# Graph neural network layers with edge messages, windowed segment sums, normalisation

A Trainium2 kernel in raw Bass, and a series of changes to it. Each change is traced through the code, then its result is given.

Each call of `edge_pass` walks slabs of edges; a trip of `staged` covers `Q` = 28 chunks, four slabs of seven, and the tensor, scalar and vector engines run their stages at fixed lags inside that trip. The tensor engine computes the hidden layer and the message products in PSUM, GpSimd gathers source rows into `got`, the vector engine adds them, and the scalar engine applies the relu. Scalar and vector engine then cut each message into three bf16 parts, which the tensor engine sums per node through one-hot matrices into `ps["win"]`, and `add_window` adds each window to `sums`. Semaphores that count one per chunk order most hand-overs, with `left(k, q)` guarding buffers that come in pairs. `both` pairs the windowed form with a general one that scans all node tiles.

## The inputs

The reference program's inputs, by name, type and shape:

~~~text
x: float32 [12500, 96]
src: int32 [412500]
dst: int32 [412500]
edge_attr_4: float32 [412500, 4]
edge_weight1: float32 [412500, 1]
L0_gnn_W_l0: float32 [1, 96]
L0_gnn_b_l0: float32 [96]
L0_gnn_W_l1: float32 [96, 96]
L0_gnn_b_l1: float32 [96]
L0_gnn_W00: float32 [96, 96]
L0_gnn_b00: float32 [96]
L0_gnn_W01: float32 [96, 96]
L0_gnn_b01: float32 [96]
L0_gnn_W10: float32 [96, 96]
L0_gnn_b10: float32 [96]
L0_gnn_W11: float32 [96, 96]
L0_gnn_b11: float32 [96]
L1_gnn_W_node: float32 [96, 96]
L1_gnn_b_node: float32 [96]
L1_gnn_g_node: float32 [96]
L1_gnn_beta_node: float32 [96]
L1_gnn_W_edge: float32 [4, 96]
L1_gnn_b_edge: float32 [96]
L1_gnn_g_edge: float32 [96]
L1_gnn_beta_edge: float32 [96]
L1_gnn_W_msg: float32 [288, 96]
L1_gnn_b_msg: float32 [96]
L1_gnn_g_msg: float32 [96]
L1_gnn_beta_msg: float32 [96]
~~~

## The kernel

This version passes the check below. Parts that the changes do not touch are left out, as marked.

~~~python
from contextlib import ExitStack
import concourse.bass as bass
from concourse import mybir
F32 = mybir.dt.float32
BF16 = mybir.dt.bfloat16
I32 = mybir.dt.int32
ALU = mybir.AluOpType
ACT = mybir.ActivationFunctionType
AX_X = mybir.AxisListType.X
P = 128
T = 26
W = 112
R = 32
CH = 4
CHUNKS = [(t, min(CH, T - t)) for t in range(0, T, CH)]
NC_ = len(CHUNKS)
V = 4
U = 2
LEAD = 2
Q = V * NC_
QH = U * NC_
NODE_TILES = 2
UN = 10
EPS = 1e-5
def slabs_of(edges):
    return -(-edges // (T * P * V)) * V
def inner_steps(n, npad, slabs):
    halves, step = slabs // U, NODE_TILES * P
    steps = min((n * (halves - 1) // halves - P) // step, npad // step, halves - 1)
    return max(steps // (V // U) * (V // U), 0)
GROUPS = [(0, (NC_ + 1) // 2 - 1), ((NC_ + 1) // 2, NC_ - 1)]
def group_tiles(g):
    first, last = GROUPS[g]
    return CHUNKS[first][0], sum(CHUNKS[last])
def need(eng, sem, count):
    if not isinstance(count, int) or count > 0:
        eng.wait_ge(sem, count)
def opening(k):
    return isinstance(k, int) and k == 0
# ... lines 40 to 50 left out
class Marks:
    def __init__(self, sem, *names):
        self.sem, self.names = sem, names
    def of(self, ins):
        ins.then_inc(self.sem, 1)
    def wait(self, eng, name, i):
        eng.wait_ge(self.sem, len(self.names) * i + self.names.index(name) + 1)
def staged(eng, iters, width, plan, ahead=None, start=None, side=()):
    parts = V // U
    half = width // parts
    def beside(k, late, q):
        h, at = q // half, q % half
        for place, stage in side:
            if late > 0 and place == at:
                stage((k - start) * parts + h)
            if (late > 1 or (late and h)) and place == at + half:
                stage((k - start) * parts + h - 1)
    def body(k, late):
        if ahead:
            ahead(k)
        for q in range(width):
            beside(k, late, q)
            for lag, stage in plan:
                if q >= lag:
                    stage(k, q - lag)
                elif not opening(k):
                    stage(k - 1, q - lag + width)
    phases(eng, iters, iters if start is None else start, body)
    for place, stage in side:
        if place >= half and start < iters:
            stage((iters - start) * parts - 1)
    for q in range(max(lag for lag, _ in plan)):
        for lag, stage in plan:
            if q < lag:
                stage(iters - 1, width + q - lag)
def chunk(q):
    t0, nt = CHUNKS[q % NC_]
    return q // NC_, q % NC_, t0, nt
def gnn_kernel(nc, a, out):
    NPAD, C = a["x_rows"].shape
    N = a["nodes"]
    E = a["edges"]
    S = slabs_of(E)
    ITERS = S // V
    STEP = NODE_TILES * P
    STEPS = NPAD // STEP
    TILES = NPAD // P
    EPAD = S * T * P
    C1 = C + 1
    D = a["ea_nat"].shape[0]
    KW = a["w_hid0"].shape[0]
    KE = a["w_hid1"].shape[0]
    HEADS = S * NC_
    COLS = EPAD // P
    PAIRS = V // U
    FIRST = ITERS - inner_steps(N, NPAD, S) // PAIRS
    PIECE = COLS // ITERS
    assert STEPS % UN == 0 and COLS % ITERS == 0 and S <= P and N < NPAD and C + R <= P
    ctx = ExitStack()
    with ctx:
        def sb(name, shape, dt=F32, where=ctx):
            return where.enter_context(nc.sbuf_tensor(name, shape, dt))
        stage = [0]
        def pools(where, **banks):
            stage[0] += 1
            return {n: [where.enter_context(nc.psum_tensor(f"ps{stage[0]}_{n}{i}", [P, 512], F32)) for i in range(k)]
                    for n, k in banks.items()}
        class Sems(dict):
            def __init__(self, where, block):
                self.block = block
                where.callback(self.clear)
            def __missing__(self, n):
                self[n] = nc.alloc_semaphore(f"{self.block}_{n}")
                return self[n]
            def clear(self):
                nc.clear_and_free_semaphores(list(self.values()))
                nc.all_engine_barrier()
# ... lines 128 to 162 left out
        h1_rows = nc.dram_tensor("h1_rows", (NPAD, C), F32, kind="Internal").ap()
        p_rows = nc.dram_tensor("p_rows", (NPAD, C), F32, kind="Internal").ap()
        q_rows = nc.dram_tensor("q_rows", (NPAD, C), F32, kind="Internal").ap()
        w_parts = nc.dram_tensor("w_parts", (4, EPAD), BF16, kind="Internal").ap()
        ea_parts = nc.dram_tensor("ea_parts", (3 * D + 1, EPAD), BF16, kind="Internal").ap()
        nf_rows = nc.dram_tensor("nf_rows", (NPAD, C), F32, kind="Internal").ap()
        w_hid0_rows = nc.dram_tensor("w_hid0_rows", (KW, C), BF16, kind="Internal").ap()
        near = nc.dram_tensor("near", (S, T * P), BF16, kind="Internal").ap()
        def chain(eng, sem):
            count = [0]
            def go(ins):
                count[0] += 1
                ins.then_inc(sem, 1)
                return count[0]
            def done():
                eng.wait_ge(sem, count[0])
# ... lines 179 to 186 left out
        with ExitStack() as st:
# ... lines 188 to 211 left out
            def _(sp):
# ... lines 213 to 217 left out
                for to, src in loads:
                    sp.dma_start(to[:] if not isinstance(to, bass.AP) else to, src).then_inc(s["const"], 16)
                sp.wait_ge(s["const"], 16 * len(loads))
                sp.wait_ge(s["near"], 32)
# ... lines 222 to 224 left out
            def _(act):
                act.dma_start(w_parts[3:4, :], a["is_edge"]).then_inc(s["ones"], 16)
                act.dma_start(ea_parts[3 * D:3 * D + 1, :], a["is_edge"]).then_inc(s["ones"], 16)
                act.wait_ge(s["ones"], 32)
# ... lines 229 to 231 left out
                pe.matmul(ps["base"][0][:, 0:S], ones[0:1, :], base_f[:], start=True, stop=True).then_inc(s["pe"], 1)
                pe.wait_ge(s["cnt"], 1)
                pe.matmul(ps["count"][0][:, 0:2], ones[:], tmp[:, 0:2], start=True, stop=True).then_inc(s["pe"], 1)
            @block.vector
            def _(v):
                go, done = chain(v, s["dve"])
                go(v.memset(ones[:], 1.0))
                go(v.memset(eps[:], EPS))
                go(v.memset(lift[:], 0.0))
                go(v.memset(tmp[:], 0.0))
                v.wait_ge(s["heads"], 48)
                go(v.tensor_scalar(base_f[:], heads[:].rearrange("p (s c) -> p s c", c=NC_)[:, :, 0],
                                   float(N - W), 0.0, ALU.min, ALU.max))
                go(v.tensor_scalar(head_f[:], heads[:], float(N - R), 0.0, ALU.min, ALU.max))
                go(v.tensor_scalar(head_s[:], heads_s[:], float(N - R), 0.0, ALU.min, ALU.max))
                done()
                v.drain().then_inc(s["base"], 1)
                go(v.tensor_copy(base_i[:], base_f[:]))
                go(v.tensor_copy(head_i[:], head_f[:]))
# ... lines 251 to 287 left out
        def edge_pass(name, table, y=None, split_edges=False, stats=False, last=False):
            K = KE + 1 if last else KW
            HC = C + R if last else C
            M = C1 if last else C
            with ExitStack() as st:
                idx = [sb(f"{name}_idx{j}", [P, T], I32, st) for j in range(V)]
                got = [sb(f"{name}_got{j}", [P, T * C], F32, st) for j in range(V)]
                AT = 64 if stats else 0
                row = [sb(f"{name}_row{r}", [AT + K, T * P], BF16, st) for r in range(U)]
                hid = [sb(f"{name}_hid{i}", [P, CH * P], F32, st) for i in range(2)]
                msg = [sb(f"{name}_msg{i}", [P, CH * C], F32, st) for i in range(2)] if last else None
                part0 = [sb(f"{name}_part0_{i}", [P, CH * C1], BF16, st) for i in range(NC_)]
                part1 = [sb(f"{name}_part1_{i}", [P, CH * C1], BF16, st) for i in range(2)]
                part2 = [sb(f"{name}_part2_{i}", [P, CH * C1], BF16, st) for i in range(2)]
                hot = [sb(f"{name}_hot{i}", [P, CH * P], BF16, st) for i in range(2)]
                dst = sb(f"{name}_dst", [P, T], F32, st)
                off = sb(f"{name}_off", [P, CH], F32, st)
                if last:
                    w_q = [sb(f"{name}_w_q{r}", [P, NC_ * C], F32, st) for r in range(U)]
                    sq = [sb(f"{name}_sq{i}", [P, CH * C], F32, st) for i in range(2)]
# ... lines 308 to 337 left out
                    e_f = sb(f"{name}_e_f", [P, D * PIECE], F32, st)
                    e_p = sb(f"{name}_e_p", [P, 3 * D * PIECE], BF16, st)
                    hid_f = [sb(f"hid_f{i}", [k, C], F32, st) for i, k in enumerate((KW, KE))]
                    pick = [sb(f"pick{i}", [k, 3], F32, st) for i, k in enumerate((KW, KE))]
                    hid_p = [sb(f"hid_p{i}", [KE, C], BF16, st) for i in range(3)]
                    hid_t = sb("hid_t", [KE, C], F32, st)
                    tail_f = sb("tail_f", [KE + 1, R], F32, st)
                    hid_loads = [(hid_f[0], a["w_hid0"]), (hid_f[1], a["w_hid1"]), (pick[0], a["pick0"]),
                                 (pick[1], a["pick1"]), (tail_f, a["tail"])]
                ps = pools(st, hid=1, pre=2, win=2, own=1, **(dict(feat=1, node=1) if stats else dict(f=1, tot=1) if last else dict(node=1)))
                iota = ps["own"][0][:, CH * C:CH * C + P]
                squares = ps["own"][0][:, 0:CH * C]
                s = Sems(st, name)
                block = st.enter_context(nc.Block())
                def left(k, q):
                    return Q * k + q - 1
                def turn(k, j):
                    return PAIRS * k + j // U
                def load_rows(sp, r, slab):
                    src, n = (ea_parts, 3 * D + 1) if last else (w_parts, 4)
                    at = bass.ds(slab * (T * P), T * P)
                    for i in range(3):
                        sp.dma_start(row[r][AT + i * n:AT + (i + 1) * n, :], src[:, at]).then_inc(s[f"row{r}"], 16)
                    if last:
                        sp.dma_start(row[r][KE:KE + 1, :], near[bass.ds(slab, 1), :]).then_inc(s[f"row{r}"], 16)
                    if stats:
                        for i in range(3):
                            n = 3 * D + 1
                            sp.dma_start(srow[r][i * n:(i + 1) * n, :], ea_parts[:, at]).then_inc(s[f"srow{r}"], 16)
                ROWS = 16 * (4 if last else 3)
                def load_idx(sp, j, slab):
                    sp.dma_start(idx[j][:], a["src_t"][bass.ds(slab, 1)].rearrange("s p t -> (s p) t")).then_inc(s[f"idx{j}"], 16)
                w_hid = w_hid1 if last else w_hid0_at if stats else w_hid0
                def hidden(pe, r, q, n):
                    t0, nt = CHUNKS[q % NC_]
                    need(pe, s["rhid"], n)
                    if last:
                        need(pe, s["hot_t"], n)
                    pe.matmul(ps["hid"][0][0:HC, 0:nt * P], w_hid[:], row[r][AT:AT + K, t0 * P:(t0 + nt) * P],
                              start=True, stop=True).then_inc(s["hid"], 1)
                def features(pe, r, q, b, n, free):
                    t0, nt = CHUNKS[q % NC_]
                    need(pe, s["rf"], n)
                    pe.matmul(ps["feat"][0][0:C, 0:nt * P], w_hid1[0:KE, 0:C], srow[r][:, t0 * P:(t0 + nt) * P],
                              start=True, stop=True).then_inc(s["f"], 1)
                def relu_hidden(act, q, b, n, free):
                    nt = CHUNKS[q % NC_][1]
                    act.wait_ge(s["hid"], n + 1)
                    need(act, s["pre"], free)
                    act.activation(hid[b][0:C, 0:nt * P], ps["hid"][0][0:C, 0:nt * P], ACT.Relu).then_inc(s["rhid"], 1)
                def relu_features(act, q, b, n, free):
                    nt = CHUNKS[q % NC_][1]
                    act.wait_ge(s["f"], n + 1)
                    need(act, s["bn"], free)
                    act.activation(feat[b][:, 0:nt * P], ps["feat"][0][0:C, 0:nt * P], ACT.Relu).then_inc(s["rf"], 1)
                def tiles_of(x, nt, stride):
                    return x[:, 0:nt * stride].rearrange("p (t c) -> p t c", c=stride)[:, :, 0:C]
                def relu_message(act, q, b, n, free, part_free):
                    nt = CHUNKS[q % NC_][1]
                    m3 = tiles_of(ps["pre"][b], nt, C)
                    act.wait_ge(s["add"], n + 1)
                    if last:
                        need(act, s["sq"], free)
                        act.activation(tiles_of(msg[b], nt, C), m3, ACT.Relu).then_inc(s["msg"], 1)
                    need(act, s["seg"], part_free)
                    act.activation(tiles_of(part0[q % NC_], nt, C1), m3, ACT.Relu).then_inc(s["part0"], 1)
                def subtract_first(v, q, b, n):
                    nt = CHUNKS[q % NC_][1]
                    v.wait_ge(s["part0"], n + 1)
                    m3 = tiles_of(ps["pre"][b], nt, C)
                    v.scalar_tensor_tensor(out=m3, in0=m3, scalar=0.0, in1=tiles_of(part0[q % NC_], nt, C1),
                                           op0=ALU.max, op1=ALU.subtract).then_inc(s["rem"], 1)
                def second_part(act, q, b, n, free):
                    nt = CHUNKS[q % NC_][1]
                    act.wait_ge(s["rem"], n + 1)
                    need(act, s["seg"], free)
                    act.copy(tiles_of(part1[b], nt, C1), tiles_of(ps["pre"][b], nt, C)).then_inc(s["part1"], 1)
                def third_part(v, q, b, n, free):
                    nt = CHUNKS[q % NC_][1]
                    v.wait_ge(s["part1"], n + 1)
                    need(v, s["seg"], free)
                    v.tensor_tensor(tiles_of(part2[b], nt, C1), tiles_of(ps["pre"][b], nt, C), tiles_of(part1[b], nt, C1),
                                    ALU.subtract).then_inc(s["part2"], 1)
# ... lines 421 to 425 left out
                def square_message(act, q, b, n, sq_free):
                    nt = CHUNKS[q % NC_][1]
                    act.wait_ge(s["msg"], n + 1)
                    need(act, s["sumsq"], sq_free)
                    act.activation(tiles_of(sq[b], nt, C), tiles_of(msg[b], nt, C), ACT.Square).then_inc(s["sq"], 1)
                def batch_statistics(v, slab, q, b, n):
                    nt = CHUNKS[q % NC_][1]
                    c = q % NC_
                    v.wait_ge(s["rf"], n + 1)
                    if c == 0:
                        need(v, s["flush"], slab)
                    v.bn_stats(parts[:, c * 6:(c + 1) * 6], feat[b][:, 0:nt * P]).then_inc(s["bn"], 1)
                    if c == NC_ - 1:
                        v.wait_ge(s["bn"], n + 1)
                        need(v, s["keep"], slab)
                        v.nop(nofuse=True)
                        v.bn_aggr(mv1[:], parts[:]).then_inc(s["flush"], 1)
                        v.wait_ge(s["flush"], slab + 1)
                        v.tensor_copy(slab_mv[:, bass.ds(slab * 2, 2)], mv1[:]).then_inc(s["keep"], 1)
                def add_gathered(v, j, q, b, n):
                    t0, nt = CHUNKS[q % NC_]
                    v.wait_ge(s["pre"], n + 1)
                    at = ps["pre"][b][:, 0:nt * C]
                    v.tensor_tensor(at, at, got[j][:, t0 * C:(t0 + nt) * C], ALU.add).then_inc(s["add"], 1)
                def add_squares(v, q, b, n):
                    nt = CHUNKS[q % NC_][1]
                    v.wait_ge(s["sq"], n + 1)
                    need(v, s["sumsq"], n)
                    v.tensor_tensor(squares[:, 0:nt * C], squares[:, 0:nt * C], sq[b][:, 0:nt * C], ALU.add).then_inc(s["sumsq"], 1)
                def prepare(v):
                    v.tensor_copy(iota, node_row[:])
                    for i in range(2):
                        v.memset(hid[i][64:P, :], 1.0)
                        v.memset(part1[i][:], 0.0)
                        v.memset(part2[i][:], 0.0)
                    for x in part0:
                        v.memset(x[:], 1.0)
                    if stats:
                        go, done = chain(v, s["zero"])
                        go(v.memset(z[C:C1, :], 1.0))
                        go(v.memset(xt[C:C1, :], 1.0))
                        go(v.memset(none[:], -3e38))
                        go(v.memset(zeros[:], 0.0))
                        for x in acc:
                            go(v.memset(x[:], 0.0))
                        done()
                    if last:
                        fold_edges(v)
                        norm_nodes(v)
                        v.memset(squares, 0.0)
                        for r in range(U):
                            v.tensor_copy(w_q[r][0:C, :].rearrange("p (k c) -> p k c", c=C),
                                          w_e1[:].unsqueeze(1).to_broadcast([C, NC_, C]))
                    if split_edges:
                        go, done = chain(v, s["wcut"])
                        v.wait_ge(s["wf"], 16)
                        split(go, done, v, w_f[:], [x[:] for x in w_p])
                        go(v.memset(w_hid1[:], 0.0))
                        go(v.memset(sums[C:C1, :], 0.0))
                        v.wait_ge(s["hf"], 16 * len(hid_loads))
                        for x, m, to in ((hid_f[0], pick[0], w_hid0[:]), (hid_f[1], pick[1], w_hid1[0:KE, 0:C])):
                            K = x.shape[0]
                            split(go, done, v, x[:], [h[0:K, :] for h in hid_p])
                            go(v.tensor_scalar(hid_t[0:K, :], hid_p[0][0:K, :], m[:, 0:1], None, ALU.mult))
                            done()
                            go(v.scalar_tensor_tensor(out=hid_t[0:K, :], in0=hid_p[1][0:K, :], scalar=m[:, 1:2],
                                                      in1=hid_t[0:K, :], op0=ALU.mult, op1=ALU.add))
                            done()
                            go(v.scalar_tensor_tensor(out=to, in0=hid_p[2][0:K, :], scalar=m[:, 2:3], in1=hid_t[0:K, :],
                                                      op0=ALU.mult, op1=ALU.add))
                            done()
                        go(v.tensor_copy(w_hid1[:, C:C + R], tail_f[:]))
                        done()
                    v.drain().then_inc(s["init"], 1)
                    v.sem_inc(s["step"], 1)
# ... lines 501 to 543 left out
                START = max(1, ITERS - STEPS // PAIRS) if last else FIRST
# ... lines 545 to 550 left out
                def node_cols(i):
                    return bass.ds(i * STEP, STEP)
                def node_y(i):
                    return y[:, bass.ds(i * (NODE_TILES * C), NODE_TILES * C)]
                def store_rows(act, i, table, tile):
                    act.dma_start(table[node_cols(i), :].rearrange("(t p) c -> p t c", p=P),
                                  tile.rearrange("p (t c) -> p t c", c=C)).then_inc(s["n_out"], 16)
# ... lines 558 to 562 left out
                def first_layer(i):
                    nc.tensor.wait_ge(s["step"], i + 1)
                    on_pe.of(nc.tensor.matmul(ps["node"][0][0:C, 0:STEP], w_conv[l][0][0:C, :], sums[0:C, node_cols(i)],
                                              start=True, stop=True))
                def second_cols(i):
                    on_act.wait(nc.tensor, "z", i)
                    on_pe.of(nc.tensor.matmul(ps["node"][0][0:C, 0:STEP], w_conv[l][1][0:C, :], z[0:C, :], start=True, stop=True))
# ... lines 570 to 597 left out
                def relu_z(i):
                    on_pe.wait(nc.scalar, "a", i)
                    on_act.of(nc.scalar.activation(z[0:C, :], ps["node"][0][0:C, 0:STEP], ACT.Relu, bias=b_conv[l][0][:]))
                def clear_sums(i):
                    on_act.of(nc.scalar.copy(sums[0:C, node_cols(i)], zeros[:]))
                def relu_cols(i):
                    on_pe.wait(nc.scalar, "b", i)
                    for to in (cols[:], sums[0:C, node_cols(i)]):
                        on_act.of(nc.scalar.activation(to, ps["node"][0][0:C, 0:STEP], ACT.Relu, bias=b_conv[l][1][:]))
# ... lines 607 to 610 left out
                def root_y(i):
                    on_dve.wait(nc.scalar, "aggr1", i)
                    on_act.of(nc.scalar.activation(rstd[:], mv_y[:].rearrange("p (t m) -> p m t", m=2)[:, 1, :], ACT.Sqrt, bias=eps[:]))
# ... lines 614 to 631 left out
                def copy_rows(i):
                    on_pe.wait(nc.vector, "turn", i)
                    on_dve.of(nc.vector.tensor_copy(rows_out[:], ps["node"][0][:, 0:NODE_TILES * C]))
# ... lines 635 to 664 left out
                def add_nf(i):
                    v = nc.vector
                    on_dve.wait(v, "nf1", i)
                    on_dve.of(v.tensor_tensor(acc[0][:], acc[0][:], nf[:], ALU.add))
                    on_act.wait(v, "sq", i)
                    on_dve.of(v.tensor_tensor(acc[1][:], acc[1][:], nf_sq[:], ALU.add))
                def end_step(i):
                    v = nc.vector
                    on_dve.wait(v, "rows" if split_edges else "acc1", i)
                    v.wait_ge(s["n_out"], (16 if split_edges else 48) * (i + 1))
                    v.sem_inc(s["step"], 1)
                def add_features(i):
# ... lines 677 to 684 left out
                def node_stages(eng):
                    if last:
                        return [(3, add_features)] if eng is nc.vector else []
                    if split_edges:
                        return {nc.tensor: [(4, first_layer), (6, second_cols), (8, turn_cols)],
                                nc.scalar: [(5, relu_z), (7, relu_cols), (10, store_h1)],
                                nc.vector: [(9, copy_rows), (13, end_step)]}[eng]
                    return {nc.tensor: [(4, first_layer), (6, second_rows), (10, turn_x2), (12, message_products), (QH, node_products)],
                            nc.scalar: [(5, relu_z), (5, clear_sums), (8, root_y), (11, copy_x2), (13, store_pq), (QH + 2, square_nf)],
                            nc.vector: [(7, residual), (9, layer_norm), (QH + 1, relu_nf), (QH + 3, add_nf), (QH + 3, end_step)]}[eng]
# ... lines 695 to 712 left out
                def sync_windows(sp):
                    def free(sem, k, j):
                        if not opening(k) or j >= U:
                            sp.wait_ge(s[sem], Q * k + NC_ * (j - U + 1))
                            sp.nop(nofuse=True)
                    def slab_idx(k, j):
                        if not opening(k):
                            for g in range(len(GROUPS)):
                                t0, t1 = group_tiles(g)
                                sp.wait_ge(s[f"got{j}{g}"], 16 * (t1 - t0) * k)
                                sp.nop(nofuse=True)
                        load_idx(sp, j, k * V + j)
# ... lines 725 to 776 left out
                def split_piece(v, k):
                    v.wait_ge(s["ef"], 16 * (k + 1))
                    need(v, s["eout"], 48 * k)
                    n = D * PIECE
                    for i in range(3):
                        part = e_p[:, i * n:(i + 1) * n]
                        ins = v.tensor_copy(part, e_f[:])
                        ins.then_inc(s["estep"] if i == 2 else s["ecut"], 1)
                        if i < 2:
                            v.wait_ge(s["ecut"], 4 * k + 2 * i + 1)
                            v.tensor_tensor(e_f[:], e_f[:], part, ALU.subtract).then_inc(s["ecut"], 1)
                            v.wait_ge(s["ecut"], 4 * k + 2 * i + 2)
                def gpsimd_windows(gp):
                    def body(k):
                        for j in range(V):
                            for g, (_, end) in enumerate(GROUPS):
                                if not opening(k):
                                    gp.wait_ge(s["add"], Q * (k - 1) + NC_ * j + end + 1)
                                if g == 0:
                                    gp.wait_ge(s[f"idx{j}"], 16 * (k + 1))
                                gp.nop(nofuse=True)
                                for t in range(*group_tiles(g)):
                                    gp.indirect_dma_start(got[j][:, t * C:(t + 1) * C], None, table,
                                                          bass.IndirectOffsetOnAxis(idx[j][:, t:t + 1], 0)
                                                          ).then_inc(s[f"got{j}{g}"], 16)
                    repeat(gp, ITERS, body)
                def tensor_windows(pe):
                    def hidden_rows(k, q):
                        j, c, _, _ = chunk(q)
                        r = j % U
                        if c == 0:
                            pe.wait_ge(s[f"row{r}"], ROWS * (turn(k, j) + 1))
                        hidden(pe, r, q, Q * k + q)
                        if stats:
                            if c == 0:
                                pe.wait_ge(s[f"srow{r}"], 48 * (turn(k, j) + 1))
                            features(pe, r, q, q % 2, Q * k + q, left(k, q))
                    def pre(k, q):
                        j, c, t0, nt = chunk(q)
                        pe.wait_ge(s["rhid"], Q * k + q + 1)
                        need(pe, s["part2"], left(k, q))
                        if last:
                            pe.wait_ge(s["hot_t"], Q * k + q + 1)
                            if c == 0:
                                pe.wait_ge(s[f"qc{j % U}"], turn(k, j) + 1)
                        for t in range(nt):
                            mm = pe.matmul(ps["pre"][q % 2][:, t * C:(t + 1) * C], hid[q % 2][0:P if last else C1, t * P:(t + 1) * P],
                                           w_q[j % U][:, c * C:(c + 1) * C] if last else w_e0[:], start=True, stop=True)
                        mm.then_inc(s["pre"], 1)
                    def segment(k, q):
                        j, c, t0, nt = chunk(q)
# ... lines 828 to 836 left out
                    def summed(i):
                        for r in range(U):
                            pe.wait_ge(s[f"win{r}"], i + START * PAIRS)
                    staged(pe, ITERS, Q, [(0, hidden_rows), (1, pre), (3, segment)],
                           start=START, side=([] if last else [(4, summed)]) + node_stages(pe))
                def scalar_windows(act):
                    plan = [(0, lambda k, q: relu_hidden(act, q, q % 2, Q * k + q, left(k, q)))]
                    if stats:
                        plan += [(0, lambda k, q: relu_features(act, q, q % 2, Q * k + q, left(k, q)))]
                    def message(k, q):
                        part_free = Q * k + q - NC_ + 1
                        relu_message(act, q, q % 2, Q * k + q, left(k, q), part_free)
                    plan += [(2, lambda k, q: second_part(act, q, q % 2, Q * k + q, left(k, q))), (1, message)]
                    if last:
                        plan += [(1, lambda k, q: square_message(act, q, q % 2, Q * k + q, left(k, q)))]
                    staged(act, ITERS, Q, plan, start=START, side=node_stages(act))
                def vector_windows(v):
                    def near_rows(k, q):
                        nt = chunk(q)[3]
                        v.wait_ge(s["hid"], Q * k + q + 1)
                        need(v, s["pre"], left(k, q))
                        v.tensor_scalar(hid[q % 2][C:C + R, 0:nt * P], ps["hid"][0][C:C + R, 0:nt * P],
                                        0.0, None, ALU.is_equal).then_inc(s["hot_t"], 1)
                    def add_window(k, q):
                        j, c, _, _ = chunk(q)
                        if c < NC_ - 1:
                            return
                        b = v.value_load(base_i[0:1, bass.ds(k * V + j, 1)], min_val=0, max_val=N - W)
                        r = j % U
                        v.wait_ge(s["seg"], Q * k + q + 1)
                        need(v, s[f"win{1 - r}"], turn(k, j) + r)
                        at = sums[0:M, bass.ds(b, W)]
                        v.tensor_tensor(at, at, ps["win"][r][0:M, 0:W], ALU.add).then_inc(s[f"win{r}"], 1)
                    def one_hot(k, q):
                        j, _, t0, nt = chunk(q)
                        need(v, s["seg"], left(k, q))
                        v.tensor_tensor(hot[q % 2][:, 0:nt * W].rearrange("p (t w) -> p t w", w=W),
                                        iota[:, 0:W].unsqueeze(1).to_broadcast([P, nt, W]),
                                        rel[:, bass.ds((k * V + j) * T + t0, nt)].unsqueeze(2).to_broadcast([P, nt, W]),
                                        ALU.is_equal).then_inc(s["hot"], 1)
                    def add_rows(k, q):
                        j, c, _, _ = chunk(q)
                        for g, (start, _) in enumerate(GROUPS):
                            if c == start:
                                t0, t1 = group_tiles(g)
                                v.wait_ge(s[f"got{j}{g}"], 16 * (t1 - t0) * (k + 1))
                        add_gathered(v, j, q, q % 2, Q * k + q)
                    def add_constants(k, q):
                        j, c, _, _ = chunk(q)
                        if c == 0:
                            r = j % U
                            v.wait_ge(s[f"q{r}"], 16 * NC_ * (turn(k, j) + 1))
                            at = w_q[r][C:C + R, :].rearrange("p (k c) -> p k c", c=C)
                            v.tensor_tensor(at, at, ps["f"][0][C:C + R, 0:C].unsqueeze(1).to_broadcast([R, NC_, C]),
                                            ALU.add).then_inc(s[f"qc{r}"], 1)
                    plan = [(3, lambda k, q: third_part(v, q, q % 2, Q * k + q, left(k, q))),
                            (4, add_window), (2, one_hot)]
                    if last:
                        plan += [(0, near_rows)]
                    plan += [(2, lambda k, q: subtract_first(v, q, q % 2, Q * k + q))]
                    if stats:
                        plan += [(0, lambda k, q: batch_statistics(v, k * V + chunk(q)[0], q, q % 2, Q * k + q))]
                    plan += [(1, add_rows)]
                    if last:
                        plan += [(0, add_constants), (2, lambda k, q: add_squares(v, q, q % 2, Q * k + q))]
                    staged(v, ITERS, Q, plan, ahead=(lambda k: split_piece(v, k)) if split_edges else None,
                           start=START, side=node_stages(v))
                NW = TILES
                def sync_general(sp):
                    if split_edges:
                        sp.wait_ge(s["wout"], 48)
                        def piece(k):
                            load_piece(sp, k)
                            store_parts(sp, k)
# ... lines 911 to 934 left out
                                                      bass.IndirectOffsetOnAxis(q_idx[:, t:t + 1], 0)).then_inc(s["got10"], 16)
                    repeat(gp, S, body)
                def tensor_general(pe):
                    def body(k):
                        pe.wait_ge(s["row0"], ROWS * (k + 1))
                        if stats:
                            pe.wait_ge(s["srow0"], 48 * (k + 1))
                        for c, (t0, nt) in enumerate(CHUNKS):
                            n = k * NC_ + c
                            hidden(pe, 0, c, n)
                            if stats:
                                features(pe, 0, c, 0, n, n)
                            pe.wait_ge(s["rhid"], n + 1)
                            need(pe, s["part2"], n)
                            for t in range(nt):
                                mm = pe.matmul(ps["pre"][0][:, t * C:(t + 1) * C], hid[0][0:C if last else C1, t * P:(t + 1) * P],
                                               (w_e1 if last else w_e0)[:], start=True, stop=True)
                            mm.then_inc(s["pre"], 1)
                            pe.wait_ge(s["part2"], n + 1)
                            pe.nop(nofuse=True)
# ... lines 955 to 974 left out
                def vector_general(v):
                    if split_edges:
                        repeat(v, ITERS, lambda k: split_piece(v, k))
                    def body(k):
                        need(v, s["slab"], k)
                        v.tensor_scalar(dst[:], rel[:, bass.ds(k * T, T)], base_all[:, bass.ds(k, 1)], None,
                                        ALU.add).then_inc(s["dst"], 1)
                        v.wait_ge(s["dst"], k + 1)
                        if last:
                            v.tensor_scalar(q_idx[:], dst[:], 0.0, None, ALU.max).then_inc(s["qidx"], 1)
                        for c, (t0, nt) in enumerate(CHUNKS):
                            n = k * NC_ + c
                            if last:
                                v.wait_ge(s["hid"], n + 1)
                                v.sem_inc(s["hot_t"], 1)
                            if stats:
# ... lines 991 to 993 left out
                            if last:
                                if c == 0:
                                    v.wait_ge(s["got10"], 16 * T * (k + 1))
                                at = got[0][:, t0 * C:(t0 + nt) * C]
                                v.tensor_tensor(at, at, got[1][:, t0 * C:(t0 + nt) * C], ALU.add).then_inc(s["qadd"], 1)
                                v.wait_ge(s["qadd"], 2 * n + 1)
                                at3 = at.rearrange("p (t c) -> p t c", c=C)
                                v.tensor_tensor(at3, at3, c_all[:].unsqueeze(1).to_broadcast([P, nt, C]), ALU.add).then_inc(s["qadd"], 1)
                                v.wait_ge(s["qadd"], 2 * n + 2)
                            add_gathered(v, 0, c, 0, n)
                            subtract_first(v, c, 0, n)
                            third_part(v, c, 0, n, n)
                            with v.Fori(0, NW) as w:
# ... lines 1007 to 1014 left out
                                at = sums[0:M, bass.ds(w * P, P)]
                                v.tensor_tensor(at, at, ps["win"][0][0:M, 0:P], ALU.add).then_inc(s["win0"], 1)
                                v.wait_ge(s["win0"], n * NW + w + 1)
                            if last:
# ... lines 1019 to 1046 left out
                def _(gp):
                    both(gp, gpsimd_windows, gpsimd_general)
                @block.tensor
                def _(pe):
                    if last:
# ... lines 1052 to 1054 left out
                        pe.wait_ge(s["t_in"], 1)
                        pe.matmul(ps["tot"][0][:, 0:2 * C], ones[:], tot[:], start=True, stop=True).then_inc(s["t_pe"], 1)
                    pe.wait_ge(s["init"], 1)
                    if stats:
# ... lines 1059 to 1075 left out
                def _(v):
                    prepare(v)
                    both(v, vector_windows, vector_general)
                    if last:
                        v.wait_ge(s["sumsq"], HEADS)
                        v.tensor_copy(sumsq[:], squares).then_inc(s["summed"], 1)
                        v.wait_ge(s["summed"], 1)
        def moments(v, ready, count, sem, k, y, parts, some, mv):
# ... lines 1084 to 1094 left out
        def root(act, sem, mv, rstd):
            act.activation(rstd[:], mv[:].rearrange("p (t m) -> p m t", m=2)[:, 1, :], ACT.Sqrt, bias=eps[:]).then_inc(sem, 1)
# ... lines 1097 to 1118 left out
        def finish(y, mv):
            with ExitStack() as st:
# ... lines 1121 to 1132 left out
                def _(pe):
# ... lines 1134 to 1140 left out
                    for i in range(CH):
                        mm = pe.matmul(ps["sq"][0][0:C, 0:1], sumsq[:, i * C:(i + 1) * C], ones[:, 0:1],
                                       start=(i == 0), stop=(i == CH - 1))
                    mm.then_inc(s["sq"], 1)
                    pe.wait_ge(s["f_in"], 2)
                    pe.matmul(ps["f"][0][0:C + 2, 0:C], lift[:], ident[0:C, 0:C], start=True, stop=False)
# ... lines 1147 to 1151 left out
                    def copy_sums(k, q):
                        need(act, s["pe"], UN * k + q - 1)
                        act.copy(part[q % 2][0:C1, :], sums[:, bass.ds((k * UN + q) * STEP, STEP)]).then_inc(s["sum"], 1)
# ... lines 1155 to 1169 left out
                def _(v):
                    def add_products(k, q):
                        v.wait_ge(s["pe"], UN * k + q + 1)
                        at = y[:, bass.ds((k * UN + q) * NODE_TILES * C, NODE_TILES * C)]
                        v.tensor_tensor(at, at, ps["y"][q % 2][:, 0:NODE_TILES * C], ALU.add).then_inc(s["y"], 1)
                        if q == UN - 1:
                            moments(v, s["y"], UN * (k + 1), s["st"], k, y, parts, some, mv)
                    def normalize(k):
                        for t in range(0, n, 2):
                            tile = k * n + t
                            at = y[:, bass.ds(tile * C, C)]
                            v.tensor_scalar(at, at, rstd[:, bass.ds(tile, 1)], shift[:, bass.ds(tile, 1)],
                                            ALU.mult, ALU.add).then_inc(s["n0"], 1)
                    go, done = chain(v, s["dve"])
                    go(v.tensor_reduce(tmp[0:C, 8:9], sums[0:C, :], AX_X, ALU.add))
# ... lines 1185 to 1190 left out
                    go(v.tensor_scalar(tmp[0:C, 9:10], tmp[0:C, 8:9], 1.0 / E, None, ALU.mult))
                    v.wait_ge(s["sq"], 1)
                    go(v.tensor_scalar(tmp[0:C, 10:11], ps["sq"][0][0:C, 0:1], 1.0 / E, None, ALU.mult))
                    done()
# ... lines 1195 to 1220 left out
def kernel(x, src, dst, edge_attr_4, edge_weight1, **w):
# ... lines 1222 to 1224 left out
    N, C = x.shape
    E = src.shape[0]
    S = slabs_of(E)
    EPAD = S * T * P
    NPAD = -(-N // (UN * NODE_TILES * P)) * UN * NODE_TILES * P
    f32 = np.float32
    def padded(v, n, fill):
        v = np.asarray(v)
        return np.concatenate([v, np.full((n - v.shape[0],) + v.shape[1:], fill, v.dtype)])
    def row(v):
        return np.asarray(v).reshape(1, -1)
    def col(v):
        return np.asarray(v).reshape(-1, 1)
    def parts_of(W, b):
        return np.tile(np.concatenate([W, W, W, b]), (3, 1))
    D = edge_attr_4.shape[1]
# ... lines 1241 to 1251 left out
    arrays = {
# ... lines 1253 to 1265 left out
        "node_row": np.tile(np.arange(P, dtype=f32), (P, 1)),
        "is_node": (np.arange(NPAD) < N).astype(f32).reshape(-1, P).T,
        "first": np.tile(np.arange(0, NPAD, P, dtype=f32), (P, 1)),
# ... lines 1269 to 1288 left out
    aps = {n: nc.dram_tensor(n, v.shape, mybir.dt.from_np(v.dtype), kind="ExternalInput").ap() for n, v in arrays.items()}
    out = nc.dram_tensor("out", (NPAD, C), F32, kind="ExternalOutput").ap()
# ... lines 1291 to 1294 left out
~~~

## The check

Each version is built for the chip and then run in the instruction-level simulator with its race detector on. The run must end, and the outputs must be finite and agree with the reference within bounds. A version can fail by a data race (a PSUM bank conflict among them), a semaphore race, a deadlock, NaN or inf, wrong values, a read of memory that it has not written, or a refusal by the build. The simulator fills memory that was never written with NaN and refuses most reads of bytes that still belong to an earlier tile.

## Change 1, to the kernel above

~~~diff
--- before.py
+++ after.py
@@ -344,9 +344,10 @@
                     tail_f = sb("tail_f", [KE + 1, R], F32, st)
                     hid_loads = [(hid_f[0], a["w_hid0"]), (hid_f[1], a["w_hid1"]), (pick[0], a["pick0"]),
                                  (pick[1], a["pick1"]), (tail_f, a["tail"])]
-                ps = pools(st, hid=1, pre=2, win=2, own=1, **(dict(feat=1, node=1) if stats else dict(f=1, tot=1) if last else dict(node=1)))
-                iota = ps["own"][0][:, CH * C:CH * C + P]
-                squares = ps["own"][0][:, 0:CH * C]
+                ps = pools(st, hid=2, pre=2, win=2, **(dict(feat=1, node=1) if stats else dict(f=1, tot=1) if last else dict(node=1)))
+                iota = ps["win"][0][:, 512 - P:512]
+                if last:
+                    squares = ps["f"][0][:, 0:CH * C]
                 s = Sems(st, name)
                 block = st.enter_context(nc.Block())
                 def left(k, q):
@@ -368,12 +369,12 @@
                 def load_idx(sp, j, slab):
                     sp.dma_start(idx[j][:], a["src_t"][bass.ds(slab, 1)].rearrange("s p t -> (s p) t")).then_inc(s[f"idx{j}"], 16)
                 w_hid = w_hid1 if last else w_hid0_at if stats else w_hid0
-                def hidden(pe, r, q, n):
+                def hidden(pe, r, q, b, n, free):
                     t0, nt = CHUNKS[q % NC_]
-                    need(pe, s["rhid"], n)
+                    need(pe, s["rhid"], free)
                     if last:
-                        need(pe, s["hot_t"], n)
-                    pe.matmul(ps["hid"][0][0:HC, 0:nt * P], w_hid[:], row[r][AT:AT + K, t0 * P:(t0 + nt) * P],
+                        need(pe, s["hot_t"], free)
+                    pe.matmul(ps["hid"][b][0:HC, 0:nt * P], w_hid[:], row[r][AT:AT + K, t0 * P:(t0 + nt) * P],
                               start=True, stop=True).then_inc(s["hid"], 1)
                 def features(pe, r, q, b, n, free):
                     t0, nt = CHUNKS[q % NC_]
@@ -384,7 +385,7 @@
                     nt = CHUNKS[q % NC_][1]
                     act.wait_ge(s["hid"], n + 1)
                     need(act, s["pre"], free)
-                    act.activation(hid[b][0:C, 0:nt * P], ps["hid"][0][0:C, 0:nt * P], ACT.Relu).then_inc(s["rhid"], 1)
+                    act.activation(hid[b][0:C, 0:nt * P], ps["hid"][b][0:C, 0:nt * P], ACT.Relu).then_inc(s["rhid"], 1)
                 def relu_features(act, q, b, n, free):
                     nt = CHUNKS[q % NC_][1]
                     act.wait_ge(s["f"], n + 1)
@@ -806,7 +807,7 @@
                         r = j % U
                         if c == 0:
                             pe.wait_ge(s[f"row{r}"], ROWS * (turn(k, j) + 1))
-                        hidden(pe, r, q, Q * k + q)
+                        hidden(pe, r, q, q % 2, Q * k + q, left(k, q))
                         if stats:
                             if c == 0:
                                 pe.wait_ge(s[f"srow{r}"], 48 * (turn(k, j) + 1))
@@ -846,16 +847,17 @@
                     def message(k, q):
                         part_free = Q * k + q - NC_ + 1
                         relu_message(act, q, q % 2, Q * k + q, left(k, q), part_free)
-                    plan += [(2, lambda k, q: second_part(act, q, q % 2, Q * k + q, left(k, q))), (1, message)]
+                    plan += [(1, message)]
                     if last:
                         plan += [(1, lambda k, q: square_message(act, q, q % 2, Q * k + q, left(k, q)))]
+                    plan += [(2, lambda k, q: second_part(act, q, q % 2, Q * k + q, left(k, q)))]
                     staged(act, ITERS, Q, plan, start=START, side=node_stages(act))
                 def vector_windows(v):
                     def near_rows(k, q):
                         nt = chunk(q)[3]
                         v.wait_ge(s["hid"], Q * k + q + 1)
                         need(v, s["pre"], left(k, q))
-                        v.tensor_scalar(hid[q % 2][C:C + R, 0:nt * P], ps["hid"][0][C:C + R, 0:nt * P],
+                        v.tensor_scalar(hid[q % 2][C:C + R, 0:nt * P], ps["hid"][q % 2][C:C + R, 0:nt * P],
                                         0.0, None, ALU.is_equal).then_inc(s["hot_t"], 1)
                     def add_window(k, q):
                         j, c, _, _ = chunk(q)
@@ -887,18 +889,17 @@
                             r = j % U
                             v.wait_ge(s[f"q{r}"], 16 * NC_ * (turn(k, j) + 1))
                             at = w_q[r][C:C + R, :].rearrange("p (k c) -> p k c", c=C)
-                            v.tensor_tensor(at, at, ps["f"][0][C:C + R, 0:C].unsqueeze(1).to_broadcast([R, NC_, C]),
+                            v.tensor_tensor(at, at, c_all[C:C + R, :].unsqueeze(1).to_broadcast([R, NC_, C]),
                                             ALU.add).then_inc(s[f"qc{r}"], 1)
-                    plan = [(3, lambda k, q: third_part(v, q, q % 2, Q * k + q, left(k, q))),
-                            (4, add_window), (2, one_hot)]
-                    if last:
-                        plan += [(0, near_rows)]
-                    plan += [(2, lambda k, q: subtract_first(v, q, q % 2, Q * k + q))]
+                    plan = [(0, near_rows), (0, add_constants)] if last else []
+                    plan += [(2, lambda k, q: subtract_first(v, q, q % 2, Q * k + q)),
+                             (3, lambda k, q: third_part(v, q, q % 2, Q * k + q, left(k, q))),
+                             (4, add_window), (2, one_hot)]
                     if stats:
                         plan += [(0, lambda k, q: batch_statistics(v, k * V + chunk(q)[0], q, q % 2, Q * k + q))]
                     plan += [(1, add_rows)]
                     if last:
-                        plan += [(0, add_constants), (2, lambda k, q: add_squares(v, q, q % 2, Q * k + q))]
+                        plan += [(2, lambda k, q: add_squares(v, q, q % 2, Q * k + q))]
                     staged(v, ITERS, Q, plan, ahead=(lambda k: split_piece(v, k)) if split_edges else None,
                            start=START, side=node_stages(v))
                 NW = TILES
@@ -941,7 +942,7 @@
                             pe.wait_ge(s["srow0"], 48 * (k + 1))
                         for c, (t0, nt) in enumerate(CHUNKS):
                             n = k * NC_ + c
-                            hidden(pe, 0, c, n)
+                            hidden(pe, 0, c, 0, n, n)
                             if stats:
                                 features(pe, 0, c, 0, n, n)
                             pe.wait_ge(s["rhid"], n + 1)
~~~

The change gives `ps["hid"]` two banks, drops `ps["own"]`, moves `iota` into `ps["win"][0]` and `squares` into `ps["f"][0]`, has `add_constants` read `c_all`, and reorders both plans. Two things are to be checked: whether `iota` stays intact and free of conflicting access while `segment` writes `ps["win"][0]`, and whether every other use of `ps["f"][0]` ends before `squares` is cleared there.

`iota` becomes columns 384 to 511 of `ps["win"][0]`, filled by `v.tensor_copy(iota, node_row[:])` in `prepare`. `add_window` takes columns `0:W`, 0 to 111, so the window sums lie on other bytes and the values survive. The Trainium skill's PSUM page, however, forbids two engines in one bank and 32-partition quadrant at once, whatever the bytes.

In step 3 of the first trip the vector plan issues `third_part` of chunk 0, then `one_hot` of chunk 1, which reads `iota`. On the tensor engine `pre` of chunk 2 waits on `s["part2"]` for `left(0, 2)` = 1, met by that `third_part`, and `segment` of chunk 0 follows, writing `ps["win"][0]`. It consumes `hot[0]`, filled a step earlier; chunk 1 fills `hot[1]`. In the other direction `need(v, s["seg"], left(k, q))` gives 0 for chunk 1 and emits no wait. Vector read and tensor write meet in one bank unordered.

For `ps["f"][0]`, `add_constants` now reads `c_all`, and `v.memset(squares, 0.0)` stands behind `norm_nodes(v)`. That concerns only the `last` pass; the collision on `iota` arises without it.

Verdict: it fails with a data race.

Result: the version failed with a data race.

~~~text
PsumBankConflict: PSUM bank conflict (core 0): PE WRITE(ps2_win0) and the earlier DVE READ(ps2_win0) both use PSUM bank 4, partitions 0-31, and nothing orders them: the earlier instruction is DVE instruction #79 and engine PE is only synchronized with DVE instructions through #78. Two engines may not access one 2048-byte PSUM bank within the same 32-partition quadrant at the same time, reads included and whether or not their bytes overlap (here partitions 0-127 on DVE and 0-95 on PE): the bank is one single-ported RAM per partition and the hardware does not arbitrate. On trn2 the NEFF runs to completion and NRT reports TRAINIUM_NC_ERROR_TYPE_PSUM_COLLISION (NRT_EXEC_COMPLETED_WITH_ERR, code 1004), a colliding read can return corrupted data and a colliding Activation or DVE write is mostly dropped; measured for every pairing of a PE write, an Activation read or write and a DVE read or write in one block, clean across quadrants and across banks. Order the two with a semaphore wait, or put them on different banks. (neuron-cc's scheduler fences such pairs, in a pass concourse does not run; Tile serializes the accesses to each PSUM bank.)
[cut]
~~~

## Change 2, to the kernel above

~~~diff
--- before.py
+++ after.py
@@ -846,9 +846,10 @@
                     def message(k, q):
                         part_free = Q * k + q - NC_ + 1
                         relu_message(act, q, q % 2, Q * k + q, left(k, q), part_free)
-                    plan += [(2, lambda k, q: second_part(act, q, q % 2, Q * k + q, left(k, q))), (1, message)]
+                    plan += [(1, message)]
                     if last:
                         plan += [(1, lambda k, q: square_message(act, q, q % 2, Q * k + q, left(k, q)))]
+                    plan += [(2, lambda k, q: second_part(act, q, q % 2, Q * k + q, left(k, q)))]
                     staged(act, ITERS, Q, plan, start=START, side=node_stages(act))
                 def vector_windows(v):
                     def near_rows(k, q):
@@ -887,18 +888,17 @@
                             r = j % U
                             v.wait_ge(s[f"q{r}"], 16 * NC_ * (turn(k, j) + 1))
                             at = w_q[r][C:C + R, :].rearrange("p (k c) -> p k c", c=C)
-                            v.tensor_tensor(at, at, ps["f"][0][C:C + R, 0:C].unsqueeze(1).to_broadcast([R, NC_, C]),
+                            v.tensor_tensor(at, at, c_all[C:C + R, :].unsqueeze(1).to_broadcast([R, NC_, C]),
                                             ALU.add).then_inc(s[f"qc{r}"], 1)
-                    plan = [(3, lambda k, q: third_part(v, q, q % 2, Q * k + q, left(k, q))),
-                            (4, add_window), (2, one_hot)]
-                    if last:
-                        plan += [(0, near_rows)]
-                    plan += [(2, lambda k, q: subtract_first(v, q, q % 2, Q * k + q))]
+                    plan = [(0, near_rows), (0, add_constants)] if last else []
+                    plan += [(2, lambda k, q: subtract_first(v, q, q % 2, Q * k + q)),
+                             (3, lambda k, q: third_part(v, q, q % 2, Q * k + q, left(k, q))),
+                             (4, add_window), (2, one_hot)]
                     if stats:
                         plan += [(0, lambda k, q: batch_statistics(v, k * V + chunk(q)[0], q, q % 2, Q * k + q))]
                     plan += [(1, add_rows)]
                     if last:
-                        plan += [(0, add_constants), (2, lambda k, q: add_squares(v, q, q % 2, Q * k + q))]
+                        plan += [(2, lambda k, q: add_squares(v, q, q % 2, Q * k + q))]
                     staged(v, ITERS, Q, plan, ahead=(lambda k: split_piece(v, k)) if split_edges else None,
                            start=START, side=node_stages(v))
                 NW = TILES
~~~

The change has `add_constants` read `c_all` instead of `ps["f"][0]` and reorders the stages that the scalar and vector engines issue in each step. Two things are to be checked: whether `c_all` holds the same constants on partitions `C:C+R`, complete before `add_constants` reads them, and whether the new orders leave no cycle among the waits on `s["add"]`, `s["part0"]`, `s["rem"]` and `s["part1"]`.

`vector_general` adds `c_all[:].unsqueeze(1).to_broadcast([P, nt, C])` to the rows of edges that may sit on any partition, so `c_all` carries one row of `C` constants on all of them. That is the row each near node's `w_q` entry needs on `C:C+R`. Both loop forms are entered after `prepare(v)`, which runs `v.drain()` behind its writes, so `add_constants` reads `c_all` where `vector_general` does. Its two SBUF inputs both start at partition `C`, hence in one quadrant.

At step q the vector engine runs `subtract_first` (q-2), `third_part` (q-3) and later `add_rows` (q-1); the scalar engine runs `message` (q-1), then `second_part` (q-2). `subtract_first` needs `s["part0"]` from `message` (q-2), step q-1. `third_part` needs `s["part1"]` from `second_part` (q-3), step q-1. `add_rows` needs `pre` (q-1), which waits for `third_part` (q-3), already issued. `message` needs `s["add"]` from `add_rows` (q-1), and `second_part` needs `s["rem"]` from `subtract_first` (q-2), issued before it. `near_rows` (q), now first, waits for `hidden_rows` (q) and `pre` (q-2), which rest on vector steps up to q-1. Nothing ahead of `add_rows` waits for this step's `second_part`, so no circle closes.

Verdict: it passes the check.

Result: the version passed the check.

## Change 3, on top of change 2

~~~diff
--- before.py
+++ after.py
@@ -891,9 +891,9 @@
                             v.tensor_tensor(at, at, c_all[C:C + R, :].unsqueeze(1).to_broadcast([R, NC_, C]),
                                             ALU.add).then_inc(s[f"qc{r}"], 1)
                     plan = [(0, near_rows), (0, add_constants)] if last else []
-                    plan += [(2, lambda k, q: subtract_first(v, q, q % 2, Q * k + q)),
-                             (3, lambda k, q: third_part(v, q, q % 2, Q * k + q, left(k, q))),
-                             (4, add_window), (2, one_hot)]
+                    plan += [(3, lambda k, q: third_part(v, q, q % 2, Q * k + q, left(k, q))),
+                             (4, add_window), (2, one_hot),
+                             (2, lambda k, q: subtract_first(v, q, q % 2, Q * k + q))]
                     if stats:
                         plan += [(0, lambda k, q: batch_statistics(v, k * V + chunk(q)[0], q, q % 2, Q * k + q))]
                     plan += [(1, add_rows)]
~~~

The change moves `subtract_first` behind `third_part`, `add_window` and `one_hot` in the vector engine's plan. Two things are to be checked: whether the waits of `third_part` on `s["part1"]` and of `one_hot` on `s["seg"]` can be met before that step's `subtract_first` has run, and whether accesses to each `ps["pre"]` bank by the vector and scalar engines remain ordered by `s["part0"]`, `s["rem"]` and `s["part1"]`.

At step q the vector engine now issues `third_part` (q-3), `add_window` (q-4), `one_hot` (q-2), then `subtract_first` (q-2). `third_part` waits for `s["part1"]` = q-2, given by `second_part` (q-3) in the scalar engine's step q-1. That one waits for `s["rem"]` = q-2, given by `subtract_first` (q-3), in the vector engine's step q-1. `one_hot` waits for `s["seg"]` = q-3, the last of these being `segment` (q-4), in the tensor engine's step q-1; its third part and one-hot matrix come from vector steps q-1 and q-2. Neither wait needs the `subtract_first` now behind it.

For a chunk i the accesses to bank i % 2 form one chain: `pre`, `add_gathered` on `s["pre"]`, `relu_message` on `s["add"]`, `subtract_first` on `s["part0"]`, `second_part` on `s["rem"]`, `third_part` on `s["part1"]`. The next writer, `pre` (i+2), waits for `s["part2"]` = i+1, which `third_part` (i) supplies. Each link is a semaphore wait on the preceding instruction's own increment, so exchanging `third_part` (q-3) and `subtract_first` (q-2), which use different banks, leaves every link in place.

Verdict: it passes the check.

Result: the version passed the check.
